# A change to a kernel

A Trainium2 kernel in raw Bass for eight cores. Each change is traced through the code before it is run; then its result is given, and at the end why.

## The inputs

From the reference program:

~~~python
kernel_name = 'mk_seq_postln_d1_jaxref_1024_d92851'
def setup_inputs(seed: int = 0):
    np.random.seed(seed)
    _w = jnp.asarray
    def _L0_attn_setup():
        import jax, jax.numpy as jnp
        import numpy as np
        import math
        D_MODEL = 1024
        N_HEADS = 16
        D_K = D_MODEL // N_HEADS
        MAX_REL = 32
        key = jax.random.key(seed)
        ks = jax.random.split(key, 8)
        B, S = (8, 1024)
        x = jax.random.normal(ks[0], (B, S, D_MODEL), dtype=jnp.float32)
        scale = 1.0 / math.sqrt(D_MODEL)
        Wq = jax.random.normal(ks[1], (D_MODEL, D_MODEL), dtype=jnp.float32) * scale
        Wk = jax.random.normal(ks[2], (D_MODEL, D_MODEL), dtype=jnp.float32) * scale
        Wv = jax.random.normal(ks[3], (D_MODEL, D_MODEL), dtype=jnp.float32) * scale
        Wo = jax.random.normal(ks[4], (D_MODEL, D_MODEL), dtype=jnp.float32) * scale
        b_o = jnp.zeros((D_MODEL,), dtype=jnp.float32)
        rel_k_emb = jax.random.normal(ks[5], (2 * MAX_REL + 1, D_K), dtype=jnp.float32) * 0.02
        rel_v_emb = jax.random.normal(ks[6], (2 * MAX_REL + 1, D_K), dtype=jnp.float32) * 0.02
        return {'x': x, 'Wq': Wq, 'Wk': Wk, 'Wv': Wv, 'Wo': Wo, 'b_o': b_o, 'rel_k_emb': rel_k_emb, 'rel_v_emb': rel_v_emb}
    _L0_attn_in = _L0_attn_setup()
    def _L0_ffn_setup():
        import jax, jax.numpy as jnp
        import numpy as np
        B, S, D_MODEL, D_HIDDEN = (4, 2048, 1024, 4096)
        def act_quant(x):
            scale = 127.0 / jnp.clip(jnp.max(jnp.abs(x), axis=-1, keepdims=True), 1e-05)
            return jnp.clip(jnp.round(x * scale), -128, 127) / scale
        def weight_quant(w):
            scale = 1.0 / jnp.clip(jnp.mean(jnp.abs(w)), 1e-05)
            return jnp.clip(jnp.round(w * scale), -1, 1) / scale
        def bit_linear(x, w):
            xq = x + jax.lax.stop_gradient(act_quant(x) - x)
            wq = w + jax.lax.stop_gradient(weight_quant(w) - w)
            return jnp.einsum('bsd,hd->bsh', xq, wq)
        def depthwise_conv1d(x_bcl, w, b):
            y = jax.lax.conv_general_dilated(x_bcl, w, window_strides=(1,), padding=[(1, 1)], dimension_numbers=('NCH', 'OIH', 'NCH'), feature_group_count=x_bcl.shape[1])
            return y + b[None, :, None]
        key = jax.random.key(seed)
        ks = jax.random.split(key, 5)
        lim1 = 1.0 / np.sqrt(D_MODEL)
        lim2 = 1.0 / np.sqrt(D_HIDDEN)
        limc = 1.0 / np.sqrt(3.0)
        return {'x': jax.random.normal(ks[0], (B, S, D_MODEL), dtype=jnp.float32), 'w1': jax.random.uniform(ks[1], (D_HIDDEN, D_MODEL), jnp.float32, -lim1, lim1), 'conv_w': jax.random.uniform(ks[2], (D_HIDDEN, 1, 3), jnp.float32, -limc, limc), 'conv_b': jax.random.uniform(ks[3], (D_HIDDEN,), jnp.float32, -limc, limc), 'w2': jax.random.uniform(ks[4], (D_MODEL, D_HIDDEN), jnp.float32, -lim2, lim2)}
    _L0_ffn_in = _L0_ffn_setup()
    _d = {
        "L0_attn_x": _L0_attn_in["x"],
        "L0_attn_Wq": _L0_attn_in["Wq"],
        "L0_attn_Wk": _L0_attn_in["Wk"],
        "L0_attn_Wv": _L0_attn_in["Wv"],
        "L0_attn_Wo": _L0_attn_in["Wo"],
        "L0_attn_b_o": _L0_attn_in["b_o"],
        "L0_attn_rel_k_emb": _L0_attn_in["rel_k_emb"],
        "L0_attn_rel_v_emb": _L0_attn_in["rel_v_emb"],
        "L0_ffn_w1": _L0_ffn_in["w1"],
        "L0_ffn_conv_w": _L0_ffn_in["conv_w"],
        "L0_ffn_conv_b": _L0_ffn_in["conv_b"],
        "L0_ffn_w2": _L0_ffn_in["w2"],
    }
    _x0 = _d["L0_attn_x"]
    _d["L0_attn_x"] = jax.random.normal(jax.random.fold_in(jax.random.key(seed), 1), (8, 2048, 1024), dtype=_x0.dtype)
    del _x0
    return _d
~~~

## The kernel

This version passes the check below. Parts that the changes do not touch are left out, as marked.

~~~python
import numpy as np
import concourse.bass as bass
import concourse.mybir as mybir
from contextlib import ExitStack
from concourse.bass_utils import run_bass_kernel_spmd
F32 = mybir.dt.float32
BF16 = mybir.dt.bfloat16
FP8 = mybir.dt.float8e4
AF = mybir.ActivationFunctionType
ALU = mybir.AluOpType
AX = mybir.AxisListType.X
RND_C = 1.5 * 2 ** 23
LOW = -3.0e38
S, D, H, DH = 2048, 1024, 16, 4096
NT, KC, HC = S // 128, D // 128, DH // 128
# ... lines 16 to 21 stand in the diff
CPAD = 8 * CW + 96
LP = 320
USLOT = 4 * 128 * (LP + 1)
FSLOT = 8 * 128 * LP
SB_BYTES = 212832
F0_AT = 80
ABS_AT = 24
ABS_LATE = 12
WS_AT = 44
class Prog:
    def __init__(self):
        self.nc = bass.Bass("TRN2", target_bir_lowering=False)
# ... lines 34 to 37 left out
    def _dram(self):
        dt = self.nc.dram_tensor
        self.x_in = dt("x_in", [S, D], F32, kind="ExternalInput")
        self.xt_in = dt("xt_in", [D, S], F32, kind="ExternalInput")
# ... lines 42 to 52 left out
        self.out_d = dt("out", [S, D], F32, kind="ExternalOutput")
        self.f_d = dt("f_d", [1, 2 * FSLOT + 256], BF16)
        self.u_d = dt("u_d", [1, 4 * USLOT], BF16)
        self.w1q_d = dt("w1q_d", [128, KC * DH], FP8)
        self.w2q_d = dt("w2q_d", [128, HC * D], FP8)
        self.x1_d = dt("x1_d", [S, D], F32)
    def _sbuf(self):
# ... lines 60 to 63 left out
        def at(name, cols, dtype, alias=None, rows=128):
            n = (cols * mybir.dt.size(dtype) + 31) & ~31
            off = top[0] if alias is None else alias
            if alias is None:
                top[0] += n
            return nc.alloc_sbuf_tensor_at(name, [rows, cols], dtype, offset=off)
        o_kt, o_qt, o_vh, o_vl, o_a = (base + 32768 * i for i in range(5))
        o_w = o_a + 65536
        top[0] = o_w
        self.kt = at("kt", 8 * S, BF16, o_kt)
        self.qt = at("qt", 8 * S, BF16, o_qt)
        self.vh = at("vh", NT * D, BF16, o_vh)
        self.vl = at("vl", NT * D, BF16, o_vl)
        self.xt = at("xt", KC * S, BF16, o_a)
        self.wk = at("wk", KC * D, BF16, o_a + 32768)
        self.wv = at("wv", KC * D, BF16, o_a + 32768)
        self.wq = at("wq", KC * D, BF16, o_a + 49152)
        K = 1024
        self.pt = at("pt", NPT * 1024, BF16, o_a)
        self.pw = at("pw", 8 * WIN, BF16, o_a + 12 * K)
        self.ut = at("ut", 2 * 1024, BF16, o_a + 15 * K)
# ... lines 85 to 90 stand in the diff
        self.m8 = at("m8", 32, F32, o_a + 29 * K + 384)
        self.onesf = at("onesf", 128, F32, o_a + 29 * K + 512)
        self.xr = [at("xr%d" % i, D, F32, o) for i, o in enumerate(
            (o_w + 4 * K, o_w + 8 * K, o_a, o_a + 4 * K, o_a + 8 * K))]
        self.bob = at("bob", D, F32, o_w + 4 * K)
        self.bop = at("bop", 2 * D, BF16, o_w + 8 * K)
        self.bo3 = at("bo3", D, BF16, o_w)
        self.ones3 = at("ones3", 128, BF16, o_w + 2 * K)
        self.wo = at("wo", KC * D, BF16, o_a + 32 * K)
        self.qtmp = at("qtmp", 3 * D, F32, o_a + 12 * K)
        self.xq = at("xq", 2 * D, BF16, o_a + 24 * K)
        self.w1q = at("w1q", KC * DH, FP8, o_kt)
        self.xq2 = at("xq2", HC * 512, BF16, o_qt)
        self.xqt = at("xqt", KC * S, BF16, o_vh)
        self.h2 = at("h2", HC * 512, F32, o_a)
        self.w2s = at("w2s", 3 * 4096, FP8, o_vl)
        self.y = at("y", 4 * D, F32, o_vl + 12 * K)
        self.acc2 = at("acc2", 2 * 512, F32, o_vl + 28 * K)
        self.habs = at("habs", 2048, F32, o_w + 4 * K)
# ... lines 110 to 120 left out
        self.ident = at("ident", 128, BF16)
# ... lines 122 to 137 left out
    def _psum(self):
        nc = self.nc
        self.pss = [nc.alloc_psum_tensor("pss%d" % i, [128, 1024], F32) for i in range(3)]
        self.psc = nc.alloc_psum_tensor("psc", [128, 512], F32)
        self.psm = nc.alloc_psum_tensor("psm", [128, 512], F32)
    def bank(self, i):
        if i < 6:
            return self.pss[i // 2][:, (i % 2) * 512:(i % 2) * 512 + 512]
        return self.psc[:, :] if i == 6 else self.psm[:, :]
    def _count(self):
        self.ej, n = {}, 0
        for T in range(NSTEP):
            a, s = divmod(T, 16)
            b, u = divmod(T - LAG, 16)
            if a + 1 < NPAIR and s < 4:
                self.ej["F", a + 1, s] = n
                n += 1
            if 0 <= b < NPAIR:
                self.ej["S", b, u] = n
                n += 2
# ... lines 158 to 163 stand in the diff
            if T == WS_AT + 2:
                self.ej["ws", 0, 0] = n
                n += 1
    def rbank(self, j):
        return self.bank(j % 3)
    def ebank(self, j):
        return self.bank(3 + j % 3)
    def window(self, t):
        return (32 if t == 0 else 0), (160 if t == NT - 1 else WIN)
    def kinds(self, g, u):
        r = u - 4 * g
# ... lines 175 to 180 left out
    def sp_consts(self, e):
# ... lines 182 to 184 left out
        e.dma_start(out=self.rv64[:, :], in_=bass.AP(self.rv_in, 64 * 64, [[0, 128], [1, 64]])).then_inc(s["c_in"], 16)
        e.dma_start(out=self.rv0[:, :], in_=bass.AP(self.rv_in, 0, [[0, 128], [1, 64]])).then_inc(s["c_in"], 16)
# ... lines 187 to 189 left out
        for i in range(2):
            e.dma_start(out=bass.AP(self.f_d, i * FSLOT, [[LP, 1024], [1, LP]]),
                        in_=bass.AP(self.zrow, 0, [[320, 128], [0, 8], [1, LP]])).then_inc(s["z_out"], 16)
        e.dma_start(out=bass.AP(self.u_d, 0, [[USLOT // 32, 128], [320, 16], [1, 320]]),
                    in_=bass.AP(self.zrow, 0, [[320, 128], [0, 16], [1, 320]])).then_inc(s["z_out"], 16)
        e.dma_start(out=bass.AP(self.u_d, 16 * 320, [[USLOT // 32, 128], [1, 16]]),
                    in_=self.zrow[:, 0:16]).then_inc(s["z_out"], 16)
        e.dma_start(out=bass.AP(self.f_d, 2 * FSLOT, [[256, 1], [1, 256]]),
                    in_=self.zrow[0:1, 0:256]).then_inc(s["z_out"], 16)
    def dve_consts(self, e):
        s = self.sem
        e.memset(self.zrow[:, :], 0.0).then_inc(s["c_set"], 1)
        e.memset(self.ident[:, :], 1.0)
# ... lines 203 to 218 left out
        e.tensor_scalar(self.gk[:, 0:128], bass.AP(self.rkt, 0, [[65, 128], [0, 128]]),
# ... lines 220 to 224 left out
    def gp_consts(self, e):
        s = self.sem
        e.wait_ge(s["c_set"], 2)
        e.affine_select(self.ident[:, :], self.ident[:, :], [[-1, 128]],
# ... lines 229 to 231 left out
    def gp_load(self, e):
        s = self.sem
        def part(dst, src, i, sem):
            e.dma_start(out=dst[:, i * 2048:(i + 1) * 2048],
                        in_=bass.AP(src, i * 256 * D, [[D, 128], [128 * D, 2], [1, D]])).then_inc(s[sem], 16)
# ... lines 237 to 239 left out
        def columns(nb, i, sem):
            e.dma_start(out=bass.AP(self.xt, i * 4 * S + nb * 512, [[KC * S, 128], [S, 4], [1, 512]]),
                        in_=bass.AP(self.xt_in, i * 512 * S + nb * 512, [[S, 128], [128 * S, 4], [1, 512]])
# ... lines 243 to 257 left out
        for hp in range(2):
# ... lines 259 to 269 left out
    def pe_proj(self, e):
        s = self.sem
        for kc in range(KC):
            if kc % 2 == 0:
                e.wait_ge(s["wk_in%d" % (kc // 2)], 16)
            if kc % 4 == 0:
                e.wait_ge(s["x_in0" + "ab"[kc // 4]], 16)
            for p in range(8):
                m = e.matmul(self.bank(p), self.wk[:, kc * D + p * 128: kc * D + p * 128 + 128],
                             self.xt[:, kc * S: kc * S + 512], start=(kc == 0), stop=(kc == KC - 1))
                if kc == KC - 1:
                    m.then_inc(s["proj_ps"], 1)
        for i in range(8, 96):
# ... lines 283 to 291 left out
            if i < 64:
# ... lines 293 to 297 left out
                for kc in range(KC):
                    m = e.matmul(o, w[:, kc * D + p * 128: kc * D + p * 128 + 128],
                                 self.xt[:, kc * S + nb * 512: kc * S + nb * 512 + 512],
                                 start=(kc == 0), stop=(kc == KC - 1))
            else:
# ... lines 303 to 305 left out
                for kc in range(KC):
                    m = e.matmul(o, self.xt[:, kc * S + tt * 128: kc * S + tt * 128 + 128],
                                 self.wv[:, kc * D + hf * 512: kc * D + hf * 512 + 512],
                                 start=(kc == 0), stop=(kc == KC - 1))
# ... lines 310 to 330 left out
    def proj_dst(self, i):
        t, nb, p = (self.kt if i < 32 else self.qt), (i % 32) // 8, i % 8
        return t[:, p * S + nb * 512: p * S + nb * 512 + 512]
    def act_proj(self, e):
        s = self.sem
        for i in range(0, ABS_AT, 2):
            e.wait_ge(s["proj_ps"], i + 1)
            e.activation(self.proj_dst(i), self.bank(i % 8), AF.Copy,
                         scale=1.0 if i < 32 else 0.125).then_inc(s["proj_act"], 1)
        for i in range(64 - ABS_LATE):
            if 44 <= i < 48:
                k = i - 44
                e.wait_ge(s["f0_ps"], k + 1)
                e.activation(self.fbuf[:, 2 * k * WIN:2 * k * WIN + 2 * WIN],
                             self.bank((F0_AT + k) % 8)[:, 0:2 * WIN], AF.Copy).then_inc(s["f0"], 1)
# ... lines 346 to 360 left out
    def load_w(self, e, i, sem):
        o = self.wst[:, i % 3 * 1024: i % 3 * 1024 + 1024]
        if i < 32:
            kc, c = i // 4, i % 4 * 1024
            e.dma_start(out=o, in_=self.w1_in[kc * 128:(kc + 1) * 128, c:c + 1024]).then_inc(sem, 16)
# ... lines 366 to 368 left out
    def dve_proj(self, e):
# ... lines 370 to 382 left out
        for i in range(64, 96):
# ... lines 384 to 386 left out
            for dst, rv in ((self.vh, self.rv64), (self.vl, self.rv0)):
                v = e.tensor_add(dst[:, c:c + 512].rearrange("p (h d) -> p h d", d=64),
                                 self.bank((i + 4 if i >= F0_AT else i) % 8).rearrange("p (h d) -> p h d", d=64),
                                 bass.AP(rv, 0, [[64, 128], [0, 8], [1, 64]]))
            v.then_inc(s["proj_dve"], 1)
    def q0(self, pr):
        return (pr % 8) * S + (pr // 8) * 512
    def pe_rel(self, e, pr, i):
        s = self.sem
        j = self.ej["F", pr, i]
        if j >= 3:
            e.wait_ge(s["e_done"], j - 2)
        hs = slice(i // 2 * 64, i // 2 * 64 + 64)
        for k in range(2):
            q = self.q0(pr) + (i % 2 * 2 + k) * 128
            m = e.matmul(self.ebank(j)[:, k * WIN:(k + 1) * WIN], self.qt[hs, q:q + 128], self.gk[hs, :],
                         start=(k == 0), stop=(k == 1))
        m.then_inc(s["e_ps"], 1)
    def band_part(self, T):
        pr, st = divmod(T, 16)
        tl, c = divmod(st, 4)
# ... lines 408 to 410 left out
    def pe_first(self, e, T):
        s = self.sem
        pr, st = divmod(T, 16)
        tl, c = divmod(st, 4)
        t = (pr // 8) * 4 + tl
        a, b = self.band_part(T)
        for hp in range(2):
            j = 2 * T + hp
            if j >= 3:
                e.wait_ge(s["mx"], j - 2)
            hs = slice(hp * 64, hp * 64 + 64)
            p = (pr % 8) * S
            m = e.matmul(self.rbank(j), self.qt[hs, p + t * 128: p + t * 128 + 128],
                         self.kt[hs, p + c * 512: p + c * 512 + 512], start=True, stop=a >= b)
            if a >= b:
                m.then_inc(s["r_ps"], 1)
    def pe_first_band(self, e, T):
        s = self.sem
        pr, st = divmod(T, 16)
        tl, c = divmod(st, 4)
# ... lines 431 to 435 left out
        for hp in range(2):
            cb = 96 + (hp * 4 + tl) * CW + a - base
            e.matmul(self.rbank(2 * T + hp)[:, a - 512 * c: b - 512 * c], self.ident[:, :],
                     self.cb[pr % 3][:, cb: cb + b - a], start=False, stop=True).then_inc(s["r_ps"], 1)
    def near(self, pr, u):
        return [tl for tl in range(4) if abs(u - (pr // 8) * 4 - tl) <= 1]
    def pe_second(self, e, pr, u):
        s = self.sem
        g, p = pr // 8, (pr % 8) * S
        j = self.ej["S", pr, u]
        q = self.q0(pr)
        near = self.near(pr, u)
        for hp in range(2):
            if j + hp >= 3:
                e.wait_ge(s["e_done"], j + hp - 2)
            hs = slice(hp * 64, hp * 64 + 64)
            e.matmul(self.ebank(j + hp), self.kt[hs, p + u * 128: p + u * 128 + 128],
                     self.qt[hs, q:q + 512], start=True, stop=False)
        if u == 0:
            e.wait_ge(s["e_done"], self.ej["M", pr, 0] + 1)
        for kind, c0, c1 in self.kinds(g, u):
            for hp in range(2):
                r = slice(hp * 64, hp * 64 + 64)
                o = pr % 2 * 512
                m = e.matmul(self.ebank(j + hp)[:, c0:c1], self.sel[kind][r, :],
                             self.mrow[r, o + c0:o + c1], start=False, stop=(not near and c1 == 512))
                if not near and c1 == 512:
                    m.then_inc(s["e_ps"], 1)
    def pe_second_band(self, e, pr, u):
        s = self.sem
        j = self.ej["S", pr, u]
        near = self.near(pr, u)
        for hp in range(2):
            for tl in near:
                cb = (hp * 4 + tl) * CW + 128 * (u - (pr // 8) * 4 - tl + 1)
                m = e.matmul(self.ebank(j + hp)[:, tl * 128:tl * 128 + 128],
                             self.cb[pr % 3][:, cb:cb + 128], self.ident[:, :], start=False, stop=(tl == near[-1]))
            if near:
                m.then_inc(s["e_ps"], 1)
    def pe_window(self, e, pr, i):
        s = self.sem
        hp = i // 2
        j = self.ej["W", pr, i]
        hs = slice(hp * 64, hp * 64 + 64)
        e.wait_ge(s["e_done"], j - 2)
        for k in range(2):
# ... lines 482 to 484 left out
            q, kb = self.q0(pr) + tl * 128, (pr % 8) * S + 128 * t - 32
            e.matmul(self.ebank(j)[:, k * WIN + w0:k * WIN + w1], self.qt[hs, q:q + 128],
                     self.kt[hs, kb + w0:kb + w1], start=(k == 0), stop=False)
    def pe_window_band(self, e, pr, i):
        s = self.sem
        j = self.ej["W", pr, i]
        w = [self.window((pr // 8) * 4 + i % 2 * 2 + k) for k in range(2)]
        if w[0] == w[1]:
            m = e.matmul(self.ebank(j)[:, 0:2 * WIN].rearrange("p (a c) -> p a c", c=WIN), self.ident[:, :],
                         bass.AP(self.cb[pr % 3], 96 + 2 * i * CW, [[CPAD, 128], [CW, 2], [1, WIN]]),
                         start=False, stop=True)
        else:
            for k in range(2):
                cb = 96 + (2 * i + k) * CW
# ... lines 499 to 504 stand in the diff
        e.wait_ge(s["e_done"], j - 2)
        e.wait_ge(s["m"], 8 * (pr + 1))
        for tl in range(4):
            m = e.matmul(self.ebank(j)[:, tl * 128:tl * 128 + 128], self.mcol[:, tl * 128:tl * 128 + 128],
                         self.ident[:, :], start=True, stop=True)
        m.then_inc(s["e_ps"], 1)
    def pe_av(self, e, pr, u):
        s = self.sem
        e.wait_ge(s["e_done"], self.ej["S", pr, u] + 2)
        if u == 0 and pr:
            e.wait_ge(s["nrm"], pr)
            e.wait_ge(s["ln"], 2 * pr - 1)
        vb, pb = u * D + (pr % 8) * 128, (16 * pr + u) % NPT * 1024
        for kind, c0, c1 in self.kinds(pr // 8, u):
            v = self.vl if kind else self.vh
            for hp in range(2):
                e.matmul(self.psc[hp * 64:hp * 64 + 64, c0:c1], v[:, vb + hp * 64:vb + hp * 64 + 64],
                         self.pt[:, pb + hp * 512 + c0:pb + hp * 512 + c1], start=(u == 0 and c0 == 0), stop=False)
            for hp in range(2 if kind == 2 else 0):
                e.matmul(self.psc[hp * 64:hp * 64 + 64, c0:c1], self.dmix[:, :],
                         self.pt[:, pb + hp * 512 + c0:pb + hp * 512 + c1], start=False, stop=False)
        for hp in range(2):
            m = e.matmul(self.psm[hp * 64:hp * 64 + 64, :], self.onesb[:, 0:64],
                         self.pt[:, pb + hp * 512:pb + hp * 512 + 512], start=(u == 0), stop=(u == 15))
        m.then_inc(s["avs"], 1)
# ... lines 530 to 536 stand in the diff
                             self.ut[:, ub:ub + 512], start=False, stop=(blk == 1))
        m.then_inc(s["av"], 1)
    def pe_attention(self, e):
        s = self.sem
        e.wait_ge(s["proj_act"], ABS_AT // 2)
        e.wait_ge(s["proj_dve"], 96 - ABS_AT // 2)
        e.wait_ge(s["c_ready"], 1)
        e.wait_ge(s["c_ident"], 1)
        for T in range(NSTEP + 1):
            a, st = divmod(T, 16)
            b, u = divmod(T - LAG, 16)
            if a + 1 < NPAIR and st < 4:
                self.pe_rel(e, a + 1, st)
            if 0 <= b < NPAIR:
                self.pe_second(e, b, u)
            if a < NPAIR:
                self.pe_first(e, T)
            if 0 <= b < NPAIR and u < 4:
                self.pe_window(e, b, u)
            if 0 <= b < NPAIR:
                self.pe_second_band(e, b, u)
            if a < NPAIR:
# ... lines 559 to 564 stand in the diff
                j = self.ej["ws", 0, 0]
                e.wait_ge(s["e_done"], j - 2)
                e.wait_ge(s["w_sc"], 1)
                e.matmul(self.ebank(j)[:, 0:2], self.onesf[:, :], self.sw[:, 6:8],
                         start=True, stop=True).then_inc(s["e_ps"], 1)
            if u == 0 and b >= 1:
                self.pe_av(e, b - 1, 15)
                self.pe_band(e, b - 1)
            if 0 <= b < NPAIR and u >= 2:
                if u == 2:
                    self.pe_av(e, b, 0)
                self.pe_av(e, b, u - 1)
    def act_rel(self, e, pr, i):
        s = self.sem
        j = self.ej["F", pr, i]
        e.wait_ge(s["e_ps"], j + 1)
        if pr >= 2 and i == 0:
            if pr == 2:
                e.wait_ge(s["f0_out"], 32)
            else:
                e.wait_ge(s["f_out"], 32 * (pr - 2))
        o = ((pr % 2) * 8 + 2 * i) * WIN
        e.activation(self.fbuf[:, o:o + 2 * WIN], self.ebank(j)[:, 0:2 * WIN], AF.Copy).then_inc(s["e_done"], 1)
    def act_exp(self, e, pr, u, hp):
        s = self.sem
        j, n = self.ej["S", pr, u] + hp, 16 * pr + u
        e.wait_ge(s["e_ps"], j + 1)
        if n >= NPT:
            e.wait_ge(s["avs"], n - NPT + 1)
        o = n % NPT * 1024 + hp * 512
        e.activation(self.pt[:, o:o + 512], self.ebank(j), AF.Exp).then_inc(s["e_done"], 1)
    def act_window(self, e, pr, i):
        s = self.sem
        j, hp = self.ej["W", pr, i], i // 2
        e.wait_ge(s["e_ps"], j + 1)
        if i % 2 == 0:
            e.wait_ge(s["u_out%d" % hp], 16 * pr)
        for k in range(2):
            n = 2 * i + k
            w0, w1 = self.window((pr // 8) * 4 + n % 4)
# ... lines 605 to 610 stand in the diff
        e.wait_ge(s["e_ps"], j + 1)
        if pr >= 2:
            e.wait_ge(s["av"], pr - 1)
        o = pr % 2 * 512
        e.activation(self.mrow[:, o:o + 512], self.ebank(j), AF.Copy).then_inc(s["e_done"], 1)
    def act_ln(self, e, pr):
        s = self.sem
        e.wait_ge(s["avs"], 16 * pr + 16)
        if pr:
            e.wait_ge(s["nrm"], pr)
        e.activation(self.rec[:, :], self.psm[:, :], AF.Ln).then_inc(s["ln"], 1)
    def act_inv(self, e, pr):
        s = self.sem
        e.wait_ge(s["ln"], 2 * pr + 1)
        e.activation(self.rec[:, :], self.rec[:, :], AF.Exp, scale=-1.0).then_inc(s["ln"], 1)
    def act_attention(self, e):
        s = self.sem
        e.wait_ge(s["proj_dve"], 96 - ABS_AT // 2)
        for T in range(NSTEP + 2):
            a, st = divmod(T, 16)
            b, u = divmod(T - LAG, 16)
            if a + 1 < NPAIR and st < 4:
                self.act_rel(e, a + 1, st)
            if 4 <= T < 4 + ABS_LATE:
                self.act_abs_w(e, 60 - ABS_LATE + T)
            if T == LAG:
                e.wait_ge(s["a_set"], 1)
            if 0 <= b < NPAIR:
                self.act_exp(e, b, u, 0)
            if u == 1 and b >= 1:
                self.act_ln(e, b - 1)
            if 0 <= b < NPAIR:
                self.act_exp(e, b, u, 1)
            if u == 1 and b >= 1:
# ... lines 645 to 650 stand in the diff
                j = self.ej["ws", 0, 0]
                e.wait_ge(s["e_ps"], j + 1)
                e.activation(self.sw[:, 8:10], self.ebank(j)[:, 0:2], AF.Copy).then_inc(s["e_done"], 1)
    def mxcol(self, pr, hp, tl, c):
        return ((pr % 2 * 2 + hp) * 4 + tl) * 6 + c
    def dve_max(self, e, T, hp):
        s = self.sem
        pr, st = divmod(T, 16)
        tl, c = divmod(st, 4)
        g = pr // 8
        edge = 128 * (4 * g + tl) - 32
# ... lines 662 to 664 left out
        e.wait_ge(s["r_ps"], j + 1)
        k = min(max(edge - 512 * c, 0), 512)
        if k:
            r = e.reduce_max(self.mx[:, o + c:o + c + 1], b[:, 0:k], axis=AX)
        if k < 512:
            n = o + c + (2 if tl == 0 else 1) if k == 0 else o + g + 1
            r = e.reduce_max(self.mx[:, n:n + 1], b[:, k:512], axis=AX)
        r.then_inc(s["mx"], 1)
    def dve_rowmax(self, e, pr, part):
# ... lines 674 to 676 left out
        mx = self.mx[:, pr % 2 * 48:pr % 2 * 48 + 48].rearrange("p (t c) -> p t c", c=6)
        dl = bass.AP(self.cb[pr % 3], 96, [[CPAD, 128], [CW, 8]])
        def col(i):
            return bass.AP(self.mcol, i, [[512, 128], [64, 2], [128, 4]])
        if part == 0:
            e.wait_ge(s["mx"], 32 * (pr + 1))
# ... lines 683 to 686 left out
            e.reduce_max(far, mx[:, :, 0:g + 1], axis=AX).then_inc(s["m"], 1)
            e.reduce_max(near, mx[:, :, g + 1:6], axis=AX).then_inc(s["m"], 1)
        if part == 1:
            e.wait_ge(s["m"], k + 2)
            e.tensor_add(far, far, dl).then_inc(s["m"], 1)
            if pr:
                e.wait_ge(s["e_ps"], self.ej["M", pr - 1, 0] + 1)
# ... lines 694 to 696 left out
        if part == 2:
            e.wait_ge(s["m"], k + 5)
            if pr:
                e.wait_ge(s["e_done"], self.ej["W", pr - 1, 3] + 1)
# ... lines 701 to 704 left out
    def dve_normalise(self, e, pr):
        s = self.sem
        e.wait_ge(s["av"], pr + 1)
        e.wait_ge(s["ln"], 2 * pr + 2)
        q = self.q0(pr)
        e.tensor_mul(self.qt[:, q:q + 512], self.psc[:, :], self.rec[:, :]).then_inc(s["nrm"], 1)
    def dve_attention(self, e):
        s = self.sem
        e.wait_ge(s["proj_ps"], 96)
        e.memset(self.mx[:, :], LOW).then_inc(s["mlow"], 1)
        e.wait_ge(s["mlow"], 1)
        for T in range(NSTEP + 2):
            a, st = divmod(T, 16)
            b, u = divmod(T - LAG, 16)
            if a < NPAIR:
                if st == 0 and a >= 2:
                    e.wait_ge(s["m"], 8 * (a - 1))
                if st == 0 and a in (16, 17, 24, 25):
                    n = (16, 17, 24, 25).index(a)
                    e.memset(bass.AP(self.mx, a % 2 * 48 + a // 8, [[96, 128], [24, 2]]), LOW).then_inc(s["mlow"], 1)
                    e.wait_ge(s["mlow"], n + 2)
                self.dve_max(e, T, 0)
            if 1 <= a <= NPAIR and st < 2:
                self.dve_rowmax(e, a - 1, 2 * st)
            if a < NPAIR:
                self.dve_max(e, T, 1)
            if 1 <= a <= NPAIR and st == 0:
# ... lines 732 to 734 left out
            if T == 16 * 24 + LAG - 2:
                for hp in range(2):
                    e.wait_ge(s["u_out%d" % hp], 16 * 24)
                e.memset(bass.AP(self.pw, 3 * WIN + 160, [[8 * WIN, 128], [4 * WIN, 2], [1, 32]]),
# ... lines 739 to 745 left out
    def dve_wscale(self, e):
        s, sw = self.sem, self.sw
        e.wait_ge(s["e_done"], self.ej["ws", 0, 0] + 1)
# ... lines 749 to 753 left out
    def gp_ternary(self, e):
# ... lines 755 to 759 left out
        for i in range(64):
# ... lines 761 to 773 left out
            else:
                e.dma_start(out=bass.AP(self.w2q_d, (i - 32) * 512, [[HC * D, 128], [HC * 512, 2], [1, 512]]),
# ... lines 776 to 780 left out
    def sp_rel_out(self, e, pr, hp):
        s = self.sem
        e.wait_ge(s["e_done"], self.ej["F", pr, 2 * hp + 1] + 1)
        if pr >= 2 and hp == 0:
            self.skewed(e, pr - 2)
        self.rel_out(e, pr, hp, s["f_out"])
    def rel_out(self, e, pr, hp, sem):
        par = pr % 2
        e.dma_start(out=bass.AP(self.f_d, par * FSLOT + hp * 4 * 128 * LP, [[LP, 128], [128 * LP, 4], [1, WIN]]),
                    in_=bass.AP(self.fbuf, (par * 8 + 4 * hp) * WIN, [[16 * WIN, 128], [WIN, 4], [1, WIN]])
# ... lines 791 to 796 left out
    def sp_rel_back(self, e, pr):
        s = self.sem
        e.wait_ge(s["f_out"], 32 * pr)
        if pr == 2:
            e.wait_ge(s["a_set"], 1)
        if pr >= 3:
            e.wait_ge(s["av"], pr - 2)
        self.rel_back(e, pr, s["c_skew%d" % (pr % 3)])
    def rel_back(self, e, pr, sem):
        par = pr % 2
        for hp in range(2):
            e.dma_start(out=bass.AP(self.cb[pr % 3], 96 + 4 * hp * CW, [[CPAD, 128], [CW, 4], [1, WIN]]),
                        in_=bass.AP(self.f_d, par * FSLOT + hp * 4 * 128 * LP + 127,
                                    [[LP - 1, 128], [128 * LP, 4], [1, WIN]])).then_inc(sem, 16)
    def sp_window(self, e, pr, hp):
        s, par = self.sem, pr % 2
        e.wait_ge(s["e_done"], self.ej["W", pr, 2 * hp + 1] + 1)
# ... lines 814 to 833 stand in the diff
        for a in range(NPAIR + 1):
            b = a - 1
            if a + 1 < NPAIR:
                for hp in range(2):
                    self.sp_rel_out(e, a + 1, hp)
            if a == 0:
                self.sp_abs(e, 67 - ABS_LATE, 69 - ABS_LATE)
            if b >= 0:
                self.sp_window(e, b, 0)
            if a + 1 < NPAIR:
                self.sp_rel_back(e, a + 1)
# ... lines 845 to 870 left out
    def sp_oproj(self, e):
# ... lines 872 to 874 left out
        e.dma_start(out=self.bob[:, :], in_=bass.AP(self.bo_in, 0, [[0, 128], [1, D]])).then_inc(s["bo_in"], 16)
        e.dma_start(out=self.cw[:, :], in_=self.cw_in[:, :]).then_inc(s["cwb_in"], 16)
        e.dma_start(out=self.cbi[:, :], in_=self.cb_in[:, :]).then_inc(s["cwb_in"], 16)
        e.wait_ge(s["bo"], 8)
        self.sp_x(e, 0)
        self.sp_x(e, 1)
        e.wait_ge(s["av"], NPAIR)
        for tt in range(2, 5):
            self.sp_x(e, tt)
        e.wait_ge(s["nrm"], NPAIR)
        for i in range(4):
            e.dma_start(out=self.w1q[:, i * 8192:(i + 1) * 8192],
                        in_=self.w1q_d[:, i * 8192:(i + 1) * 8192]).then_inc(s["w1q_in"], 16)
        for tt in range(NT):
# ... lines 889 to 899 stand in the diff
        e.wait_ge(s["wo_in"], 64)
# ... lines 901 to 906 stand in the diff
                for kc in range(KC):
                    e.matmul(self.pss[tt % 3][:, hf * 512:(hf + 1) * 512],
                                 self.qt[:, kc * S + tt * 128: kc * S + tt * 128 + 128],
                                 self.wo[:, kc * D + hf * 512: kc * D + hf * 512 + 512],
                                 start=(kc == 0), stop=False)
# ... lines 912 to 917 stand in the diff
        s = self.sem
        x = self.xr[tt % 5][:, :]
        e.wait_ge(s["o_ps"], tt + 1)
        e.wait_ge(s["xr_in%d" % (tt % 5)], 16 * (tt // 5 + 1))
        e.tensor_add(x, self.pss[tt % 3][:, :], x).then_inc(s["z"], 1)
        e.wait_ge(s["z"], tt + 1)
        e.bn_stats(self.st1(tt, 0, 6), x[:, 0:512])
        e.bn_stats(self.st1(tt, 6, 6), x[:, 512:1024]).then_inc(s["bn"], 1)
        e.wait_ge(s["bn"], 2 * tt + 1)
        e.bn_aggr(self.st1(tt, 12, 2), self.st1(tt, 0, 12).rearrange("p (a c) -> p a c", c=6)).then_inc(s["bn"], 1)
    def dve_inv1(self, e, tt):
# ... lines 929 to 935 left out
        s = self.sem
        e.wait_ge(s["xh"], tt + 1)
        e.tensor_reduce(self.st1(tt, 17), self.xr[tt % 5][:, :], axis=AX, op=ALU.max,
                        apply_absolute_value=True).then_inc(s["n1"], 1)
        e.wait_ge(s["n1"], 5 * tt + 3)
        e.tensor_scalar(self.st1(tt, 18), self.st1(tt, 17), 1e-5, 1.0 / 127.0, ALU.max, ALU.mult).then_inc(s["n1"], 1)
        e.wait_ge(s["n1"], 5 * tt + 4)
        e.tensor_scalar(self.st1(tt, 20), self.st1(tt, 18), self.sw[:, 0:1], None, ALU.mult)
        e.reciprocal(self.st1(tt, 19), self.st1(tt, 18)).then_inc(s["n1"], 1)
    def dve_quant1(self, e, tt):
# ... lines 946 to 952 stand in the diff
        for i in range(NT + 3):
            if 1 <= i <= NT:
                self.dve_inv1(e, i - 1)
            if i >= 3:
                e.wait_ge(self.sem["n1"], 5 * (i - 2))
                self.dve_quant1(e, i - 3)
                e.wait_ge(self.sem["xq1"], i - 2)
            if i < NT:
                self.dve_sum1(e, i)
            if 1 <= i <= NT:
# ... lines 963 to 983 stand in the diff
        return (self.pss[1][:, 512:1024], self.pss[2][:, 0:512], self.pss[2][:, 512:1024], self.psc[:, :])[tl]
    def sp_w2(self, e, q):
        s = self.sem
        if q >= 3:
            e.wait_ge(s["f2"], q - 2)
        c = q % 8 * 4096
        e.dma_start(out=self.w2s[:, q % 3 * 4096: q % 3 * 4096 + 4096],
# ... lines 991 to 998 stand in the diff
            self.sp_w2(e, q)
        for b in range(4):
            for tl in range(4):
                r = b * 512 + tl * 128
                if b:
                    e.wait_ge(s["out%d" % tl], 16 * b)
                e.dma_start(out=self.y[:, tl * D:(tl + 1) * D],
                            in_=self.x1_d[r:r + 128, :]).then_inc(s["y_in%d" % tl], 16)
            for q in range(8 * b + 5 if b else 3, 8 * b + 13):
                if q < 32:
# ... lines 1009 to 1014 left out
        for tl in range(4):
            e.wait_ge(s["out%d" % tl], 64)
    def pe_f1(self, e, f):
# ... lines 1018 to 1021 left out
        for kc in range(KC):
            m = e.matmul(self.f1bank(f), self.w1q[:, kc * DH + hc * 128: kc * DH + hc * 128 + 128],
                         self.xqt[:, kc * S + b * 512: kc * S + b * 512 + 512],
                         start=(kc == 0), stop=(kc == KC - 1))
# ... lines 1026 to 1042 left out
            for tl in range(4):
                if q and j % 4 == 0 and i == 0:
                    e.wait_ge(s["ev"], 4 * (q // 4 - 1) + tl + 1)
                m = self.pe_f2_one(e, q, i, tl)
        if c == 3:
            m.then_inc(s["f2"], 1)
    def pe_f2_one(self, e, q, i, tl):
        hc = q % 4 * 8 + i
        return e.matmul(self.f2bank(tl), self.xq2[:, hc * 512 + tl * 128: hc * 512 + tl * 128 + 128],
                        self.w2s[:, q % 3 * 4096 + i * 512: q % 3 * 4096 + i * 512 + 512],
                        start=(hc == 0), stop=(hc == HC - 1))
# ... lines 1054 to 1062 stand in the diff
        if b:
            e.wait_ge(s["q"], HC * b)
        else:
            e.wait_ge(s["hl_pre"], 2)
        for tl in range(4):
            m = e.matmul(self.psm[:, tl * 128:(tl + 1) * 128], self.acc2[:, tl * 128:(tl + 1) * 128],
                         self.identf[:, :], start=True, stop=True, is_transpose=True)
        m.then_inc(s["am_T"], 1)
        if b < 3:
            self.pe_f1(e, n + 1)
        e.wait_ge(s["s2"], 4 * (b + 1))
        for tl in range(4):
            m = e.matmul(self.psm[:, tl * 128:(tl + 1) * 128], self.s2c[:, tl * 128:(tl + 1) * 128],
                         self.identf[:, :], start=True, stop=True)
        m.then_inc(s["s2_ps"], 1)
        if b < 3:
# ... lines 1079 to 1087 stand in the diff
                             bass.AP(self.xqt, kc * S + 511, [[KC * S, 128], [512, 3], [1, 2]]),
                             start=(kc == 0), stop=(kc == KC - 1))
        m.then_inc(s["hal_ps"], 1)
        e.wait_ge(s["z"], NT)
        for b in range(5):
            for j in range(8):
                for c in range(4):
                    if b < 4 and not (b and j == 0 and c < 3):
                        self.pe_f1(e, b * HC + 4 * j + c)
                    if b:
                        self.pe_f2(e, b - 1, j, c)
# ... lines 1099 to 1113 left out
    def act_abs(self, e, b, v):
# ... lines 1115 to 1120 left out
        else:
            if v >= 3:
                e.wait_ge(s["ab"], 16 * b + v - 2)
            elif b:
                e.wait_ge(s["ab"], 16 * b)
            o = self.habs[:, v % 2 * 1024:v % 2 * 1024 + 1024]
        e.activation(o, self.h2[:, v * 1024:(v + 1) * 1024], AF.Abs).then_inc(s["sa"], 1)
    def act_ffn(self, e):
        s = self.sem
        e.wait_ge(s["cwb_in"], 32)
        for b in range(4):
            for j in range(8):
                f = b * HC + 4 * j
                if f == 0:
                    e.wait_ge(s["x1_out2"], 16 * 3)
# ... lines 1136 to 1144 stand in the diff
                self.act_ident(e, f + 1)
                if j:
                    self.act_abs(e, b, 2 * j - 1)
                if b >= 2 and j == 1:
                    self.act_sd2(e, b - 2)
                if b >= 2 and j == 2:
                    for tl in range(4):
                        self.act_norm2(e, b - 2, tl)
                self.act_ident(e, f + 2)
                self.act_ident(e, f + 3)
                if f == 0:
                    for m in range(2):
                        e.wait_ge(s["x1_out%d" % m], 16 * ((NT - m + 4) // 5))
# ... lines 1158 to 1165 left out
    def act_sd2(self, e, b):
        s = self.sem
        e.wait_ge(s["n2"], 18 * b + 16)
        e.activation(self.n2s[:, 8:12], bass.AP(self.n2s, 1, [[16, 128], [2, 4]]), AF.Sqrt,
# ... lines 1170 to 1175 left out
        e.activation(y, y, AF.Identity, bias=self.neg2[:, tl:tl + 1],
                     scale=self.n2s[:, 12 + tl:13 + tl]).then_inc(s["yn"], 1)
# ... lines 1178 to 1211 left out
    def dve_scale2(self, e, b):
# ... lines 1213 to 1215 left out
        e.reduce_max(q2[:, 0:4], self.psm[:, :].rearrange("p (t c) -> p t c", c=128), axis=AX).then_inc(s["s2"], 1)
# ... lines 1217 to 1222 left out
        e.tensor_scalar(self.s2c[:, :].rearrange("p (t c) -> p t c", c=128),
                        bass.AP(self.q2, 8, [[20, 128], [1, 4], [0, 128]]), 127.0, None,
                        ALU.mult).then_inc(s["s2"], 1)
    def dve_mul2(self, e, b, p):
# ... lines 1227 to 1230 left out
        e.tensor_mul(h, h, bass.AP(self.psm, 0, [[512, 128], [0, 2], [1, 512]])).then_inc(s["qm"], 2)
# ... lines 1232 to 1256 left out
        for tl in range(4):
# ... lines 1258 to 1261 left out
        for tl in range(4):
# ... lines 1263 to 1265 left out
    def dve_inv2(self, e, b):
# ... lines 1267 to 1270 left out
        e.scalar_tensor_tensor(self.neg2[:, :], bass.AP(self.n2s, 0, [[16, 128], [2, 4]]), -1.0, n2[:, 12:16],
                               ALU.mult, ALU.mult).then_inc(s["n2"], 1)
    def dve_ffn(self, e):
# ... lines 1274 to 1276 left out
        cwj = [bass.AP(self.cw, tap * HC, [[3 * HC, 128], [1, HC], [0, 3]]) for tap in (0, 2)]
        ps = self.psm[:, 0:HC * 6].rearrange("p (c t a) -> p c t a", t=3, a=2)
# ... lines 1279 to 1333 left out
                self.dve_absmax(e, b, 14)
                if b:
                    for tl in range(4):
                        self.dve_out(e, b - 1, 1, tl)
                self.dve_absmax(e, b, 15)
                self.dve_fold(e, b)
                self.dve_scale2(e, b)
        for tl in range(4):
            self.dve_out(e, 3, 1, tl)
        self.dve_stats2(e, 3)
        self.dve_inv2(e, 3)
# ... lines 1345 to 1353 stand in the diff
        nc = self.nc
        self.a2 = [self.q2[:, 12:16], self.q2[:, 16:20]]
        with ExitStack() as ctx:
            self.sem = {n: ctx.enter_context(nc.semaphore("s_" + n)) for n in self.SEMS}
            block = ctx.enter_context(nc.Block())
            @block.tensor
            def _(e):
                self.pe_proj(e)
                self.pe_attention(e)
                self.pe_oproj(e)
                self.pe_ffn(e)
# ... lines 1365 to 1423 left out
~~~

## The check

Each version is built for the chip and then run in the instruction-level simulator with its race detector on. The run must end, and the outputs must be finite and agree with the reference within bounds. A version can fail by a data race, a semaphore race, a deadlock, NaN or inf, wrong values, a read of memory that it has not written, or a refusal by the build. The simulator fills memory that was never written with NaN and refuses most reads of bytes that still belong to an earlier tile.

## Change 1, to the kernel above

~~~diff
--- before.py
+++ after.py
@@ -16,6 +16,7 @@
 NPAIR = 32
 LAG = 20
 NSTEP = 16 * NPAIR + LAG
+XSTEPS = (8, 9, 14, 15)
 NPT = 6
 WIN = 192
 CW = WIN + 96
@@ -85,6 +86,7 @@
         self.mrow = at("mrow", 2 * 512, BF16, o_a + 19 * K)
         self.mcol = at("mcol", 512, BF16, o_a + 21 * K)
         self.rec = at("rec", 512, F32, o_a + 22 * K)
+        self.us = at("us", 1024, BF16, o_a + 30 * K)
         self.fbuf = at("fbuf", 2 * 8 * WIN, BF16, o_a + 53 * K)
         self.cb = [at("cb%d" % i, CPAD, BF16, o_a + o * K) for i, o in enumerate((59, 48, 24))]
         self.mx = at("mx", 2 * 48, F32, o_a + 29 * K)
@@ -158,6 +160,9 @@
             if 0 <= b < NPAIR and u < 4:
                 self.ej["W", b, u] = n
                 n += 1
+            if 0 <= b < NPAIR and u in XSTEPS:
+                self.ej["X", b, XSTEPS.index(u)] = n
+                n += 1
             if 1 <= a <= NPAIR and s == 2:
                 self.ej["M", a - 1, 0] = n
                 n += 1
@@ -499,6 +504,17 @@
                 m = e.matmul(self.ebank(j)[:, k * WIN + w[k][0]:k * WIN + w[k][1]], self.ident[:, :],
                              self.cb[pr % 3][:, cb + w[k][0]:cb + w[k][1]], start=False, stop=(k == 1))
         m.then_inc(s["e_ps"], 1)
+    def pe_turn(self, e, pr, i):
+        s = self.sem
+        j = self.ej["X", pr, i]
+        e.wait_ge(s["e_done"], j - 2)
+        if i % 2 == 0:
+            e.wait_ge(s["us"], 16 * (2 * pr + i // 2 + 1))
+        for tl in range(4):
+            c = tl * 256 + i % 2 * 128
+            m = e.matmul(self.ebank(j)[:, tl * 128:tl * 128 + 128], self.us[:, c:c + 128], self.ident[:, :],
+                         start=True, stop=True)
+        m.then_inc(s["e_ps"], 1)
     def pe_mrow(self, e, pr):
         s = self.sem
         j = self.ej["M", pr, 0]
@@ -530,7 +546,8 @@
     def pe_band(self, e, pr):
         s = self.sem
         for hp in range(2):
-            e.wait_ge(s["ut%d" % hp], 32 * (pr + 1))
+            if hp == 0:
+                e.wait_ge(s["e_done"], self.ej["X", pr, 3] + 1)
             for blk in range(2):
                 ub = hp * 1024 + blk * 512
                 m = e.matmul(self.psc[hp * 64:hp * 64 + 64, :], self.rvd[:, blk * 64:blk * 64 + 64],
@@ -559,6 +576,8 @@
                 self.pe_first_band(e, T)
             if 0 <= b < NPAIR and u < 4:
                 self.pe_window_band(e, b, u)
+            if 0 <= b < NPAIR and u in XSTEPS:
+                self.pe_turn(e, b, XSTEPS.index(u))
             if 1 <= a <= NPAIR and st == 2:
                 self.pe_mrow(e, a - 1)
             if T == WS_AT + 2:
@@ -605,6 +624,13 @@
             a = e.activation(self.pw[:, n * WIN + w0:n * WIN + w1], self.ebank(j)[:, k * WIN + w0:k * WIN + w1],
                              AF.Exp, bias=self.m8[:, 24 + n:25 + n])
         a.then_inc(s["e_done"], 1)
+    def act_turn(self, e, pr, i):
+        s = self.sem
+        j = self.ej["X", pr, i]
+        e.wait_ge(s["e_ps"], j + 1)
+        if pr:
+            e.wait_ge(s["av"], pr)
+        e.activation(self.ut[:, i * 512:i * 512 + 512], self.ebank(j), AF.Copy).then_inc(s["e_done"], 1)
     def act_mrow(self, e, pr):
         s = self.sem
         j = self.ej["M", pr, 0]
@@ -645,6 +671,8 @@
                 self.act_inv(e, b - 1)
             if 0 <= b < NPAIR and u < 4:
                 self.act_window(e, b, u)
+            if 0 <= b < NPAIR and u in XSTEPS:
+                self.act_turn(e, b, XSTEPS.index(u))
             if 1 <= a <= NPAIR and st == 2:
                 self.act_mrow(e, a - 1)
             if T == WS_AT + 2:
@@ -814,20 +842,20 @@
         if pr == 24 and hp == 0:
             e.wait_ge(s["a_set"], 2)
         if pr >= 2:
-            e.wait_ge(s["ut%d" % hp], 32 * (pr - 1))
+            e.wait_ge(s["us"], 16 * (2 * (pr - 2) + hp + 1))
         e.dma_start(out=bass.AP(self.u_d, (par * 2 + hp) * USLOT + 127, [[LP, 128], [128 * (LP + 1), 4], [1, WIN]]),
                     in_=bass.AP(self.pw, hp * 4 * WIN, [[8 * WIN, 128], [WIN, 4], [1, WIN]])
                     ).then_inc(s["u_out%d" % hp], 16)
     def sp_band(self, e, pr, hp):
         s, par = self.sem, pr % 2
         e.wait_ge(s["u_out%d" % hp], 16 * (pr + 1))
-        if pr:
-            e.wait_ge(s["av"], pr)
-        for blk in range(2):
-            o = hp * 1024 + blk * 512
-            e.dma_start(out=self.ut[:, o:o + 512],
-                        in_=bass.AP(self.u_d, (par * 2 + hp) * USLOT + blk * 128, [[LP + 1, 512], [1, 128]]),
-                        transpose=True).then_inc(s["ut%d" % hp], 16)
+        if hp:
+            e.wait_ge(s["e_ps"], self.ej["X", pr, 1] + 1)
+        elif pr:
+            e.wait_ge(s["e_ps"], self.ej["X", pr - 1, 3] + 1)
+        e.dma_start(out=self.us[:, :].rearrange("p (t c) -> p t c", c=256),
+                    in_=bass.AP(self.u_d, (par * 2 + hp) * USLOT, [[LP + 1, 128], [128 * (LP + 1), 4], [1, 256]])
+                    ).then_inc(s["us"], 16)
     def sp_attention(self, e):
         s = self.sem
         e.wait_ge(s["proj_dve"], 96 - ABS_AT // 2)
@@ -889,11 +917,9 @@
             m = tt % 5
             e.wait_ge(s["xh"], tt + 1)
             e.dma_start(out=self.x1_d[tt * 128:(tt + 1) * 128, :], in_=self.xr[m][:, :]).then_inc(s["x1_out%d" % m], 16)
-            e.wait_ge(s["xq1"], tt + 1)
-            e.dma_start(out=self.xqt[:, :].rearrange("p (k t) -> p k t", t=S)[:, :, tt * 128:(tt + 1) * 128],
-                        in_=self.xq[:, tt % 2 * D: tt % 2 * D + D], transpose=True).then_inc(s["xqt%d" % (tt % 2)], 16)
             if tt + 5 < NT:
                 e.wait_ge(s["x1_out%d" % m], 16 * (tt // 5 + 1))
+                e.wait_ge(s["qt1"], tt + 1)
                 self.sp_x(e, tt + 5)
     def pe_oproj(self, e):
         s = self.sem
@@ -901,6 +927,8 @@
         e.wait_ge(s["bo"], 8)
         e.wait_ge(s["nrm"], NPAIR)
         for tt in range(NT):
+            if tt >= 5:
+                self.pe_turn_xq(e, tt - 5)
             if tt >= 3:
                 e.wait_ge(s["z"], tt - 2)
             for hf in range(2):
@@ -912,6 +940,18 @@
                 m = e.matmul(self.pss[tt % 3][:, hf * 512:(hf + 1) * 512], self.ones3[:, :],
                              self.bo3[:, hf * 512:hf * 512 + 512], start=False, stop=True)
             m.then_inc(s["o_ps"], 1)
+        for tt in range(NT - 5, NT - 3):
+            self.pe_turn_xq(e, tt)
+    def pe_turn_xq(self, e, tt):
+        s = self.sem
+        e.wait_ge(s["xq1"], tt + 1)
+        if tt:
+            e.wait_ge(s["xqt"], 2 * tt)
+        for kc in range(KC):
+            m = e.matmul((self.psc, self.psm)[kc // 4][:, kc % 4 * 128:kc % 4 * 128 + 128],
+                         self.xq[:, tt % 2 * D + kc * 128: tt % 2 * D + kc * 128 + 128], self.ident[:, :],
+                         start=True, stop=True)
+        m.then_inc(s["xt_ps"], 1)
     def st1(self, tt, i, n=1):
         return self.st[:, tt % 3 * 22 + i:tt % 3 * 22 + i + n]
     def dve_sum1(self, e, tt):
@@ -946,7 +986,7 @@
         s = self.sem
         e.wait_ge(s["qt1"], tt + 1)
         if tt >= 2:
-            e.wait_ge(s["xqt%d" % (tt % 2)], 16 * (tt // 2))
+            e.wait_ge(s["xt_ps"], tt - 1)
         e.tensor_scalar(self.xq[:, tt % 2 * D: tt % 2 * D + D], self.qtmp[:, tt % 3 * D: tt % 3 * D + D], RND_C,
                         self.st1(tt, 20), ALU.subtract, ALU.mult).then_inc(s["xq1"], 1)
     def dve_norm1(self, e):
@@ -963,21 +1003,28 @@
                 self.dve_scale1(e, i - 1)
     def act_norm1(self, e):
         s = self.sem
-        for i in range(NT + 1):
-            if i >= 1:
+        for i in range(NT + 4):
+            if 1 <= i <= NT:
                 x = self.xr[(i - 1) % 5][:, :]
                 e.wait_ge(s["n1"], 5 * (i - 1) + 2)
                 e.activation(x, x, AF.Identity, bias=self.st1(i - 1, 16), scale=self.st1(i - 1, 15)).then_inc(s["xh"], 1)
             if i < NT:
                 e.wait_ge(s["bn"], 2 * i + 2)
                 e.activation(self.st1(i, 14), self.st1(i, 13), AF.Sqrt, bias=self.epsc[:, :]).then_inc(s["sd1"], 1)
-            if i >= 1:
+            if 1 <= i <= NT:
                 e.wait_ge(s["n1"], 5 * i)
                 e.wait_ge(s["xh"], i)
                 if i >= 4:
                     e.wait_ge(s["xq1"], i - 3)
                 e.activation(self.qtmp[:, (i - 1) % 3 * D: (i - 1) % 3 * D + D], self.xr[(i - 1) % 5][:, :], AF.Identity,
                              bias=self.rndc[:, :], scale=self.st1(i - 1, 19)).then_inc(s["qt1"], 1)
+            if i >= 4:
+                e.wait_ge(s["xt_ps"], i - 3)
+                for g in range(2):
+                    o = self.xqt[:, g * 4 * S:(g + 1) * 4 * S].rearrange("p (k t) -> p k t", t=S)
+                    t = (i - 4) * 128
+                    e.activation(o[:, :, t:t + 128], (self.psc, self.psm)[g][:, :].rearrange("p (k t) -> p k t", t=128),
+                                 AF.Copy).then_inc(s["xqt"], 1)
     def f1bank(self, f):
         return (self.pss[0][:, 0:512], self.pss[0][:, 512:1024], self.pss[1][:, 0:512])[f % 3]
     def f2bank(self, tl):
@@ -991,8 +1038,7 @@
                     in_=self.w2q_d[:, c:c + 4096]).then_inc(s["w2_in%d" % (q % 3)], 16)
     def sp_ffn(self, e):
         s = self.sem
-        for m in range(2):
-            e.wait_ge(s["xqt%d" % m], 16 * 8)
+        e.wait_ge(s["xqt"], 2 * NT)
         for m in range(5):
             e.wait_ge(s["x1_out%d" % m], 16 * ((NT - m + 4) // 5))
         for q in range(3):
@@ -1054,9 +1100,6 @@
     def pe_scale2(self, e, b):
         s = self.sem
         n = b * HC + HC
-        if b == 0:
-            for m in range(2):
-                e.wait_ge(s["xqt%d" % m], 16 * 8)
         if b < 3:
             self.pe_f1(e, n)
         e.wait_ge(s["ab"], 16 * (b + 1))
@@ -1079,9 +1122,10 @@
             self.pe_f1(e, n + 2)
     def pe_ffn(self, e):
         s = self.sem
+        for tt in range(NT - 3, NT):
+            self.pe_turn_xq(e, tt)
         e.wait_ge(s["w1q_in"], 64)
-        e.wait_ge(s["xqt0"], 16 * 7)
-        e.wait_ge(s["xqt1"], 16 * 6)
+        e.wait_ge(s["xqt"], 2 * NT)
         for hc in range(HC):
             for kc in range(KC):
                 m = e.matmul(self.psm[:, hc * 6:hc * 6 + 6], self.w1q[:, kc * DH + hc * 128: kc * DH + hc * 128 + 128],
@@ -1136,9 +1180,6 @@
                     e.wait_ge(s["x1_out3"], 16 * 3)
                 if f == 4:
                     e.wait_ge(s["x1_out4"], 16 * 3)
-                if f == 12:
-                    for m in range(2):
-                        e.wait_ge(s["xqt%d" % m], 16 * 8)
                 self.act_ident(e, f)
                 if j:
                     self.act_silu(e, b, 2 * j - 1)
@@ -1345,9 +1386,9 @@
     SEMS = """c_in c_set c_ready c_ident z_out a_set cb_set f0_ps f0 f0_out c0_skew wk_in0 wk_in1 wk_in2 wk_in3
         wq_in wv_in wo_in x_in0a x_in0b x_in1 x_in2 x_in3
         proj_ps proj_act proj_dve a_in0 a_in1 a_in2 w_abs w_sc w_in0 w_in1 w_in2 w_tern w_out0 w_out1 w_out2
-        r_ps mx m mlow e_ps e_done f_out c_skew0 c_skew1 c_skew2 avs av ln nrm u_out0 u_out1 ut0 ut1
+        r_ps mx m mlow e_ps e_done f_out c_skew0 c_skew1 c_skew2 avs av ln nrm u_out0 u_out1 us xt_ps
         bo_in xr_in0 xr_in1 xr_in2 xr_in3 xr_in4 bo o_ps z bn n1 xh qt1 xq1 sd1 sd2
-        x1_out0 x1_out1 x1_out2 x1_out3 x1_out4 xqt0 xqt1 w1q_in
+        x1_out0 x1_out1 x1_out2 x1_out3 x1_out4 xqt w1q_in
         cwb_in hal_ps hl_pre f1 id cv0 cv hl si sa ab am_T s2 s2_ps qm q f2 ev n2 yn
         w2_in0 w2_in1 w2_in2 y_in0 y_in1 y_in2 y_in3 out0 out1 out2 out3""".split()
     def build(self):
~~~

### Trace

1. Hunks in order.
- `XSTEPS = (8, 9, 14, 15)`.
- New `us`, 1024 BF16 (2048 B) at `o_a + 30 * K`.
- `_count` gains "X" entries after "W", before "M".
- `pe_turn` reads `us` into `ebank(j)`; `act_turn` copies that to `ut`.
- `pe_band` waits on `e_done` of X3, no longer on `ut0`/`ut1`.
- `sp_window`'s guard becomes `us`. `sp_band` becomes a plain DMA `u_d` to `us`.
- `sp_oproj` drops the xq transposing DMA and gains a `qt1` wait.
- `pe_turn_xq` goes through `psc`/`psm`; `act_norm1` evacuates to `xqt`.
- `dve_quant1` waits on `xt_ps`. Several `xqt0/1` waits go or become `xqt >= 2*NT`. The semaphore list follows.

2. Space of `us`. `m8` ends at 29K+384+128 = 29K+512, and `onesf` (512 B) ends at 30K. `us` is 30K..32K and `wo` begins at 32K. `cb2` is 24K..28.7K. During attention nothing printed shares the bytes. Before it, `xt` (o_a..32K) does; its readers are projection matmuls. The first `us` DMA waits `u_out0 >= 16`, which follows `sp_window`'s wait on ACT's W[0,1], which follows PE matmuls after all projections. Later `h2` covers it, written only after FFN results. Aliases in lines 110 to 120 are not printed.

3. Numbering of X. Does the PE's order of `e_ps` match `_count`? Per T the count is F, S(2), W, X, M, ws. The PE issues rel, second, window, bands (S then W increments), `pe_turn`, `pe_mrow`, ws. ACT goes rel, exp0, exp1, window, `act_turn`, mrow, ws. At s == 2, u = 14, so X2 and M share a step: X first in all three. ws is at T=46, u=10, so no X there. W has u < 4, never with X. The numbering agrees.

4. Ebank reuse. At u=8, S takes j, j+1 and X takes j+2; `e_done >= j` covers j-1, the previous user of that bank. At u=14, M takes j+3 and waits `e_done >= j+1`, met by exp hp0 of that step, whose `e_ps` has been issued already. Every `start=True` of the four `tl` blocks clears bits only, and none of them accumulates, so the rule for groups in one bank is respected.

5. Values of the turn. Before, ut[c, q] = u[q*(LP+1) + blk*128 + c]. Now us[p, tl, c] takes offset p*321 + tl*128*321 + c, c < 256; the largest is 511*321+255 = 164286 < USLOT = 164352. `us[:, c:c+128]` with c = tl*256 + blk*128 as stationary against `ident` gives out[c, p] in columns tl*128. `act_turn` writes `i * 512` = hp*1024 + blk*512, the `ub` of `pe_band`. A zero times a NaN would now spread between queries, but `u_d` is zeroed in full (5120+16 per partition, 128 partitions) and row p reads window index c+p-127 in -127..255, with gaps zero to the next row at 320. Window columns not written at the edges were read before too.

6. Single-buffer `us`. Could two DMAs on `us` be in flight and fill one count? (pr,1) waits `e_ps` of X[pr,1]; X[pr,0] before it waited `us >= 16*(2pr+1)`. (pr,0) waits `e_ps` of X[pr-1,3], after X[pr-1,2] waited `16*2pr`. So each DMA is issued only after the previous has fully landed and been read. The Trainium skill on DMA warns about shared semaphores with two in flight; that case does not arise. `sp_window` pr waits 16*(2(pr-2)+hp+1): the slot's last read has landed.

7. `ut` reuse. `act_turn` waits `av >= pr`, so `pe_band(pr-1)` is done; that ran at u=0 of pr, while X0 is at u=8. `pe_band(pr)` runs at T=16pr+36, X3 at 16pr+35; the last is T=531 for X3 and T=532 for the band, inside NSTEP+1 = 533 trips. One wait for hp 0 covers all four copies, since ACT is FIFO.

8. Deadlock in attention? For pair b: SP's rel_out(b+2) needs F at T=16b+19; window0 needs 16b+21; rel_back(b+2) needs av >= b, from T=16b+20; window1 needs 16b+23; band(b,0) needs X[b-1,3] at 16b+19; X[b,0] is at 16b+28. band(b,1) needs X[b,1] at 16b+29, and is needed at 16b+34. After it SP serves rel_out(b+3), F at 16b+35, with its skewed tile wanted from 16b+48. No cycle follows from these. The exact places of the `sp_band` calls are in lines 845 to 870, not printed; that is the remaining uncertainty here.

9. O-projection turns, values. out[c, t] = xq[t, kc*128+c] goes to `psc` for kc 0..3 and `psm` for 4..7; ACT writes `xqt` at (4g+k)*S + tt*128. Same layout as the old transpose. `psc`/`psm` free? PE waited `nrm >= NPAIR`; the normalise waited `ln`, so both banks have been read. The next turn waits `xqt >= 2*tt`, both copies of the preceding tile, so PE and ACT do not meet in a bank. `xqt` covers `vh`, whose readers preceded on PE.

10. Order cycle in that pipeline? At DVE trip i: quant(i-3) wants `xt_ps >= i-4`, turn(i-5). PE puts turn(i-5) after o(i-1), which wants z >= i-3: met. It wants quant(i-5), trip i-2: met, and copies of turn(i-6), ACT trip i-2, which needs sum(i-2) and scale(i-3): both from DVE trip i-2. sum(i) wants o(i), behind turn(i-5): met. ACT trip i's first Identity follows turn(i-5)'s copies: met. Tail: turns 0..10 in the loop, 11 and 12 after, 13..15 in `pe_ffn`; ACT runs to trip 19 and copies turn 15. All 16 are paired.

11. Removed xq DMA wait on SP: `sp_x(tt+5)` overwrites `xr[tt%5]`. Its readers are the x1 DMA (waited), the qtmp activation (`qt1 >= tt+1`), and `tensor_reduce`; the qtmp activation waited `n1 >= 5*(tt+1)`, after that reduce. Covered.

12. Removed FFN waits. At f=12, h2 reaches 24K, where `xq` lies; its readers are now PE turns that precede every f1 in PE order, so h2 data from f1 comes later. `pe_ffn` now waits `xqt >= 32` before reading `xqt` and before reusing `psm`, which makes the `pe_scale2` wait unnecessary. `xq` slot reuse: quant(tt) waits `xt_ps >= tt-1`, turn(tt-2). Whether an omitted line still names `xqt0` or `ut0` cannot be seen.

13. Operands: bf16 SBUF matmul operands, fp32 PSUM out, ACT reading PSUM to bf16 SBUF: all legal. `ident` has no alias, so it survives to the FFN.

14. Weighing. No fault was found. The riskiest new access is the single `us` buffer filled by two DMAs per pair; `e.wait_ge(s["e_ps"], self.ej["X", pr, 1] + 1)` and its twin close it. The remaining risk is in unprinted lines. The forecast is a pass.

Verdict before the run: it passes the check (chance of passing: 88 in 100).

### Result

The version passed the check.

## Why change 1 passed

A near version failed with a data race:

~~~text
RaceCondition: Single-core race (core 0)
WRITE(xr0_65) without proper synchronization with prior op READ(xr0_65) which is Activation instruction #1713, but this WRITE is only synchronized with Activation instructions through #1711. The current op is SDMA packets on HWDGE queue of SP (qSPDynamicHW) engines 0,1,2,3,4,5,6,7,8,9,10,11,12,13,14,15 (#339 on engine 0).
Prior Instruction I-20641 : ACT Activation out=[dt.float32@qtmp_75_set:[[3072, 128], [1, 1024]]] in=[dt.float32@xr0_65_set:[[1024, 128], [1, 1024]], dt.float32@rndc_112_set:[[1, 128], [1, 1]], dt.float32@st_111_set+19:[[66, 128], [1, 1]], 0] func=ActivationFunctionType.Identity  update:S[s_qt1]++1
[cut]
~~~

From that version to this one:

~~~diff
--- before.py
+++ after.py
@@ -920,4 +920,5 @@
             if tt + 5 < NT:
                 e.wait_ge(s["x1_out%d" % m], 16 * (tt // 5 + 1))
+                e.wait_ge(s["qt1"], tt + 1)
                 self.sp_x(e, tt + 5)
     def pe_oproj(self, e):
~~~

The easiest place to break was the refill of `xr` in `sp_oproj`. The diff removes the transposing DMA of `xq` and the wait in front of it, `e.wait_ge(s["xq1"], tt + 1)`. In the kernel before the change that wait also guarded the refill. `dve_quant1` waits on `qt1 >= tt + 1` before it raises `xq1`, so `xq1` implied that ACT had finished reading `xr[m]` into `qtmp`.

Of the waits that remain on SP, `xh` covers the reads only up to the first Identity, and `x1_out` adds only the store. The second Identity, `scale=self.st1(i - 1, 19)`, still reads the same buffer. The added line `e.wait_ge(s["qt1"], tt + 1)` before `self.sp_x(e, tt + 5)` restores the order. It covers the absmax reduce as well, because that activation had waited on `n1 >= 5*(tt+1)`.

The near version lacks only this line. Its message names a WRITE of `xr0_65` on the SP queue against the READ by Activation #1713, output `qtmp_75`, update `s_qt1`, synchronised only through #1711 (likely the `xh` Identity).

The rule comes from the code and the message: a DMA that refills a buffer whose last reader is a compute instruction, as here, must wait for that reader.

On a chip. No chip run of this version is shown, and a pass in the simulator leaves that open.

The trace in hindsight. The forecast was right. Step 11 decided the point that the near version fails: it listed the three readers of `xr` that come after the first Identity, and closed them with `x1_out`, `qt1 >= tt+1` and the `n1 >= 5*(tt+1)` behind it. Step 14 ranked the `us` buffer as riskier; step 6's counts for it hold on recount (16*(2pr+1) and 16*2pr).

Step 11's list of readers is incomplete: the add, the two `bn_stats` and the first Identity read `xr` too. They come earlier, and the `xh` wait covers them, because ACT had waited on `bn` before that Identity, so its conclusion holds. 

Step 8 left the places of the `sp_band` calls open, step 12 left open whether an unprinted line still names `xqt0` or `ut0`, and step 2 left aliases open. The pass settles all three for the simulator.

To carry over. When a DMA is removed from a queue together with the wait before it, check which later buffer refills on that queue relied on that wait, and that the remaining and added waits together cover all the buffer's readers, the last one included, not only an earlier one.
